# A change to a kernel

A Trainium2 kernel in raw Bass. Each change is traced through the code before it is run; then its result is given, and at the end why.

## The inputs

The reference program's inputs, by name, type and shape:

~~~text
x: float32 [625, 768]
src: int32 [10000]
dst: int32 [10000]
edge_type_4: int32 [10000]
L0_gnn_W1: float32 [4, 768, 768]
L0_gnn_root1: float32 [768, 768]
L0_gnn_b1: float32 [768]
L0_gnn_W2: float32 [4, 768, 768]
L0_gnn_root2: float32 [768, 768]
L0_gnn_b2: float32 [768]
L0_gnn_W3: float32 [4, 768, 768]
L0_gnn_root3: float32 [768, 768]
L0_gnn_b3: float32 [768]
L1_gnn_W1: float32 [768, 768]
L1_gnn_b1: float32 [768]
L1_gnn_W2: float32 [768, 768]
L1_gnn_b2: float32 [768]
L2_gnn_W1: float32 [768, 1024]
L2_gnn_a_src1: float32 [4, 256]
L2_gnn_a_dst1: float32 [4, 256]
L2_gnn_b1: float32 [1024]
L2_gnn_g1: float32 [1024]
L2_gnn_be1: float32 [1024]
L2_gnn_Wr1: float32 [768, 1024]
L2_gnn_br1: float32 [1024]
L2_gnn_W2: float32 [1024, 768]
L2_gnn_a_src2: float32 [1, 768]
L2_gnn_a_dst2: float32 [1, 768]
L2_gnn_b2: float32 [768]
L2_gnn_g2: float32 [768]
L2_gnn_be2: float32 [768]
L2_gnn_Wr2: float32 [1024, 768]
L2_gnn_br2: float32 [768]
L3_gnn_W1: float32 [768, 768]
L3_gnn_a_src1: float32 [8, 96]
L3_gnn_a_dst1: float32 [8, 96]
L3_gnn_b1: float32 [768]
L3_gnn_W2: float32 [768, 768]
L3_gnn_a_src2: float32 [1, 768]
L3_gnn_a_dst2: float32 [1, 768]
L3_gnn_b2: float32 [768]
~~~

## The kernel

This version passes the check below. Parts that the changes do not touch are left out, as marked.

~~~python
from contextlib import ExitStack
import concourse.bass as bass
from concourse import mybir
F32 = mybir.dt.float32
F32R = mybir.dt.float32r
BF16 = mybir.dt.bfloat16
FP16 = mybir.dt.float16
I32 = mybir.dt.int32
I16 = mybir.dt.int16
ALU = mybir.AluOpType
ACT = mybir.ActivationFunctionType
N = 625
D = 768
E = 10000
BP = 125
NB = N // BP
KC = D // 128
HW = 384
NREL = 4
RLAYERS = 3
PAIR_BASE = 4096
ET = E // BP
SWEEP = 27
CHUNKS = -(-ET // SWEEP)
ETP = SWEEP * CHUNKS
HID = 1024
HEADS2, C2 = 4, 256
HEADS3, C3 = 8, 96
WRING = 10
OH_RING = 3
RAW = 5
NEG = -1.0e30
LN_EPS = 1e-5
SLOPE = 0.2
L0_CHUNKS = 2 * KC * (NREL + 1)
PIECES1 = [(0, 384), (384, 384), (768, 256)]
PIECES = [(0, 384), (384, 384)]
K8 = HID // 128
def gemm_chunks(k, pieces):
    return k * len(pieces)
# ... lines 41 to 44 left out
NCHUNKS = BASE_L3 + 2 * gemm_chunks(KC, PIECES)
READ_ROWS = {(3, 0): 0, (4, 0): 1, (2, 1): 0}
ACT_SPLITS = (BASE_L2 + WRING - 1) // WRING * WRING
AHEAD = WRING - 1
# ... lines 49 to 75 left out
    def rows_col(self, h):
        return 2 * 512 if self.index == 2 and h == 0 else 5 * 512
    def free_count(self, i):
        last = [j for j in range(i) if self.banks[j] == self.banks[i]]
        return self.gemm0 + last[-1] + 1 if last else 0
    def used_count(self, h, k):
        return self.used0 + h * NB + k + 1 - h // self.per_group
# ... lines 83 to 86 left out
class Memory:
    def __init__(self, nc):
        base = (nc.sbuf_base + 63) // 64 * 64
        def at(name, shape, dt, offset):
            return nc.alloc_sbuf_tensor_at(name, shape, dt, offset=base + offset)
# ... lines 92 to 98 left out
        xn = x + 30016
        ah = xn + D * NB * 4
        al = ah + 50016
# ... lines 102 to 104 left out
        tail = bias + 9216
# ... lines 106 to 109 left out
        self.xh = at("xT_hi", [128, KC, N], F32R, x)
        self.xl = at("xT_lo", [128, KC, N], F32R, x + 15008)
        self.xn = at("x_nat", [128, NB, D], F32, xn)
        self.ah = at("adj_hi", [128, NREL, NB, N], F32R, ah)
        self.al = at("adj_lo", [128, NREL, NB, N], F32R, al)
        self.cnt = at("edge_counts", [128, NREL, NB, N], F32, al)
        self.ctot = at("counts_all", [128, NB, N], I16, ci)
        self.hh = at("h_hi", [128, 2, HW], F32R, h)
        self.hl = at("h_lo", [128, 2, HW], F32R, h + 2 * HW * 4)
        self.bias0 = at("rgcn_bias", [128, RLAYERS, D], F32, bias)
        self.sweep = at("sweep_sums", [128, 2, NB, N], I32, ah)
        self.odd = at("sweep_odd", [128, 2, N], I32, ah + 25024)
        self.oh_src = at("onehot_src", [128, OH_RING, N], BF16, ah + 30080)
        self.oh_dst = at("onehot_dst", [128, OH_RING, N], BF16, ah + 35136)
        self.iota = at("iota", [128, N], FP16, ah + 40192)
        edges = ah + 41472
        self.edges_i = at("edges_int", [128, 3, ET], I32, edges)
        self.src_f = at("src_f", [128, ETP], F32, edges + 960)
        self.dst_f = at("dst_f", [128, ETP], F32, edges + 1312)
        self.typ_f = at("typ_f", [128, ETP], F32, edges + 1664)
        self.val_f = at("val_f", [128, ETP], F32, edges + 2016)
        self.tmp_f = at("tmp_f", [128, ETP], F32, edges + 2368)
        self.dstp_f = at("dst_of_pair", [128, 2, ETP], F32, edges + 2720)
        self.inv = at("inv_degree", [128, NREL, N], F32, ah + 37504 + 2016)
        self.stats = at("ln_stats", [128, NB, 2, 6], F32, small)
        self.mv = at("ln_mean_var", [128, NB, 2], F32, small + 256)
        self.std = at("ln_std", [128, NB], F32, small + 320)
        self.dinv = at("gcn_dinv", [128, NB], F32, small + 384)
        self.deg = at("gcn_deg", [128, NB], F32, small + 448)
        self.xres = at("x_residual", [128, NB, D], F32, ah)
        self.ch = at("gcn_counts_hi", [128, NB, N], F32R, ah + 15360)
        self.cl = at("gcn_counts_lo", [128, NB, N], F32R, ah + 27904)
        self.cf = at("gcn_counts", [128, NB, N], F32, ah + 56416)
        self.bias1 = at("gcn_bias", [128, 2, D], F32, bias)
        self.diag = at("mask_diagonal", [128, BP], F32, ah + 68928)
        self.feat = at("features", [128, 1028 * NB], F32, ah + 15360)
        self.resid = at("residual_product", [128, NB, HID], F32, ah + 35936)
        self.prob = at("probs", [128, 5, N], F32, ah + 56416)
        self.score = at("scores", [128, 3, N], F32, ah + 68928)
# ... lines 149 to 165 left out
def program(nc, x, src, dst, etype, weights, rgcn_bias, gcn_bias, vec, out):
    ctx = ExitStack()
    with ctx:
        nc.disable_value_cache = True
        mem = Memory(nc)
        ps = ctx.enter_context(nc.psum_tensor("psum", [128, 8 * 512], F32))
        def sem(name):
            return ctx.enter_context(nc.semaphore(name))
# ... lines 174 to 187 left out
        adj_scaled = sem("adj_scaled")
        adj_hi_ready = sem("adj_hi_ready")
        adj_lo_ready = sem("adj_lo_ready")
# ... lines 191 to 202 left out
        out_done = sem("out_done")
        out_read = sem("out_read")
# ... lines 205 to 220 left out
        UNITS = 2 * NB
        T_L1 = UNITS * (1 + RLAYERS)
        H_LAYER = 2 * NREL * NB
        H_L1 = RLAYERS * H_LAYER
        TAIL = N - 512
        SWEEP_BANKS = [(5, 512, N), (6, 512, N)] + [(m, 0, 512) for m in range(NB)]
        XRES_AT, BIAS1_AT = 175, 190
        MASK_HALVES = ((0, 3 * BP), (3 * BP, N))
        def bank(b, a=0, e=512, p=BP):
            return ps[0:p, b * 512 + a:b * 512 + e]
        def rows(t, m, a, e):
            return t[0:BP, m, a:e]
        def nodes(m):
            return slice(m * BP, (m + 1) * BP)
        def unit(k, m, i):
            return [(c, m) for c in range(i * (k // 2), (i + 1) * (k // 2))]
        def unit_out(t, u):
            return t[:, u[0][0]:u[-1][0] + 1, nodes(u[0][1])]
        def unit_in(b, u):
            return ps[:, b * 512:b * 512 + len(u) * BP].rearrange("p (c n) -> p c n", c=len(u))
        def unit_bank(m, i):
            return 5 + (2 * m + i) % 3
# ... lines 243 to 264 left out
        T_Q = [T_L1 + (1 + i) * UNITS for i in range(4)]
        def score_pieces(off):
            for m in range(NB):
                a, e = off + m * BP, off + (m + 1) * BP
                cut = -(-(a + 1) // 512) * 512
                for p, q in ((a, min(e, cut)), (cut, e)):
                    if q > p:
                        yield m, p, q, p - a, q - a
        def feat(q, m, h0=0, h1=None):
            v = mem.feat[0:BP, 0:NB * q.heads * q.w].rearrange("p (m h w) -> p m h w", m=NB, h=q.heads)
            return v[:, m, h0:q.heads if h1 is None else h1, 0:q.c]
        def feat_flat(q, m, a, e):
            v = mem.feat[0:BP, 0:NB * q.heads * q.w].rearrange("p (m n) -> p m n", m=NB)
            return v[:, m, a:e]
        def features_of(q, piece):
            a, width = piece
            h, out = a // q.c, []
            while h * q.c < a + width:
                p, e = max(a, h * q.c), min(a + width, (h + 1) * q.c)
                out.append((h, p - h * q.c, e - h * q.c, p - a))
                h += 1
            return out
        def in_steps(*stages):
            for step in range(NB + max(lag for _, lag in stages)):
                for stage, lag in stages:
                    if 0 <= step - lag < NB:
                        stage(step - lag)
        @block.sync
        def _(sp):
            for i, v in enumerate((src, dst, etype)):
                sp.dma_start(mem.edges_i[0:BP, i, :], v.rearrange("(p t) -> p t", t=ET)).then_inc(edges_loaded, 16)
            sp.dma_start(mem.xn[0:BP, :, :], x.rearrange("(m p) d -> p m d", p=BP)).then_inc(x_loaded, 16)
            sp.dma_start(mem.bias0[0:BP, :, :].rearrange("p l d -> p (l d)"),
                         rgcn_bias.rearrange("(a l) d -> a (l d)", a=1).to_broadcast([BP, RLAYERS * D])
                         ).then_inc(bias_loaded, 16)
            def load(c, slot, first=False):
                if not first:
                    sp.wait_ge(w_lo_ready, c - RAW + 1)
                sp.dma_start(mem.raw[:, slot, :], weights[bass.ds(c, 1), :, :].rearrange("a p n -> p (a n)")
                             ).then_inc(raw_loaded[slot], 16)
            for c in range(RAW):
                load(c, c, first=True)
            with sp.Fori(1, XRES_AT // RAW) as i:
                for slot in range(RAW):
                    load(i * RAW + slot, slot)
            sp.wait_ge(agg_used, (2 * RLAYERS - 1) * (NREL * NB - 1) + 2 * NB)
            sp.dma_start(mem.xres[0:BP, :, :], x.rearrange("(m p) d -> p m d", p=BP)).then_inc(res_loaded, 16)
            with sp.Fori(XRES_AT // RAW, BIAS1_AT // RAW) as i:
                for slot in range(RAW):
                    load(i * RAW + slot, slot)
            sp.wait_ge(out_read, 10 * RLAYERS)
            sp.dma_start(mem.bias1[0:BP, :, :].rearrange("p l d -> p (l d)"),
                         gcn_bias.rearrange("(a l) d -> a (l d)", a=1).to_broadcast([BP, 2 * D])
# ... lines 318 to 329 left out
        def _(pool):
# ... lines 331 to 338 left out
            for r in (2, 3, 0, 1):
                nc.gpsimd.memset(mem.cnt[:, r, :, :], 0.0).then_inc(zeroed, 1)
            def split(c, slot, raw_slot, turn, first=False):
                if not first:
                    pool.wait_ge(w_used, c - WRING + 1)
                pool.wait_ge(raw_loaded[raw_slot], 16 * turn)
                pool.sem_inc(pool_turn, 1)
                nc.gpsimd.tensor_copy(mem.wh[:, slot, :], mem.raw[:, raw_slot, :]).then_inc(w_hi_ready, 1)
                pool.wait_ge(w_hi_ready, c + 1)
                nc.gpsimd.tensor_tensor(mem.wl[:, slot, :], mem.raw[:, raw_slot, :],
                                        mem.wh[:, slot, :].bitcast(F32), ALU.subtract).then_inc(w_lo_ready, 1)
            for c in range(WRING):
                split(c, c, c % RAW, c // RAW + 1, first=True)
            def split_loop(c0, c1):
                with pool.Fori(c0 // WRING, c1 // WRING) as i:
                    for j in range(WRING):
                        split(i * WRING + j, j, j % RAW, i * (WRING // RAW) + j // RAW + 1)
            def split_lo(c0, c1):
                for c in range(c0, c1):
                    pool.wait_ge(w_hi_ready, c + 1)
                    nc.gpsimd.tensor_tensor(mem.wl[:, c % WRING, :], mem.raw[:, c % RAW, :],
                                            mem.wh[:, c % WRING, :].bitcast(F32), ALU.subtract).then_inc(w_lo_ready, 1)
            split_loop(WRING, ACT_SPLITS)
            split_lo(ACT_SPLITS, Q0.end + AHEAD)
            pool.wait_ge(gemm_read, Q0.gemm0 + len(Q0.banks))
            pool.wait_ge(params_loaded, 16 * 4)
            for m in range(NB):
                r = mem.resid[0:BP, m, :]
                nc.gpsimd.tensor_tensor(r, r, mem.par[3][0:BP, :], ALU.add).then_inc(bias_added, 1)
            split_lo(Q0.end + AHEAD, Q1.end + AHEAD)
            pool.wait_ge(gemm_read, Q1.gemm0 + len(Q1.banks))
            pool.wait_ge(params_loaded, 16 * (6 + 4))
            for m in range(NB):
                r = mem.resid[0:BP, m, 0:D]
                nc.gpsimd.tensor_tensor(r, r, mem.par[3][0:BP, 0:D], ALU.add).then_inc(bias_added, 1)
                pool.wait_ge(bias_added, NB + 2 * m + 1)
                nc.gpsimd.tensor_tensor(r, r, mem.xres[0:BP, m, :], ALU.add).then_inc(bias_added, 1)
            split_lo(Q1.end + AHEAD, Q2.end + AHEAD)
            split_lo(Q2.end + AHEAD, NCHUNKS)
            pool.wait_ge(params_loaded, 16 * 18)
            for m in range(NB):
                r = mem.xres[0:BP, m, :]
                nc.gpsimd.tensor_tensor(r, r, mem.par[1][0:BP, 0:D], ALU.add).then_inc(res_biased, 1)
        @block.scalar
        def _(act):
            def turn_hi(u0, k, dst_hi, func, m):
                for i in range(2):
                    act.wait_ge(turned, u0 + (2 * m + i + 1))
                    u = unit(k, m, i)
                    nc.scalar.activation(unit_out(dst_hi, u), unit_in(unit_bank(m, i), u), func
                                         ).then_inc(xT_hi_ready, 1)
            def read_sweep(done, free, s):
                for j, (b, a, e) in enumerate(SWEEP_BANKS):
                    act.wait_ge(sweep_done, done + j + 1)
                    if j == 0:
                        act.wait_ge(decoded, free + 1)
                    if b == 5:
                        o, i = mem.sweep[0:BP, s, 0:4, 512:N], bank(5, 0, 4 * TAIL).rearrange("p (m n) -> p m n", m=4)
                    elif b == 6:
                        o, i = mem.sweep[0:BP, s, 4, 512:N], bank(6, 0, TAIL)
                    else:
                        o, i = mem.sweep[0:BP, s, b, 0:512], bank(b)
                    nc.scalar.activation(o, i, ACT.Copy).then_inc(sweep_read, 1)
            def h_hi(i, slot, scale=None):
                act.wait_ge(h_done, i + 1)
                if scale is None:
                    nc.scalar.activation(mem.hh[0:BP, slot, :], bank(5 + slot, 0, HW), ACT.Copy
                                         ).then_inc(h_hi_ready, 1)
                else:
                    nc.scalar.activation(mem.hh[0:BP, slot, :], bank(5 + slot, 0, HW), ACT.Copy, scale=scale
                                         ).then_inc(h_hi_ready, 1)
            for m in range(NB):
                turn_hi(0, KC, mem.xh, ACT.Copy, m)
            act.sem_inc(sweep_read, 1)
            with act.Fori(0, CHUNKS) as c:
                read_sweep(c * 14, c * 40, 0)
                read_sweep(c * 14 + 7, c * 40 + 20, 1)
            act.wait_ge(decoded, CHUNKS * 40 + 20 + 1)
            nc.scalar.activation(mem.ctot[0:BP, :, :], mem.cnt[0:BP, 0, :, :], ACT.Copy).then_inc(ctot_begun, 1)
            for r in range(NREL):
                act.wait_ge(adj_scaled, r + 1)
                nc.scalar.activation(mem.ah[0:BP, r, :, :], mem.cnt[0:BP, r, :, :], ACT.Copy).then_inc(adj_hi_ready, 1)
            with act.Fori(0, RLAYERS - 1) as l:
                for i in range(H_LAYER):
                    h_hi(l * H_LAYER + i, i % 2)
                for m in range(NB):
                    turn_hi(l * UNITS + UNITS, KC, mem.xh, ACT.Relu, m)
            for i in range(H_LAYER):
                h_hi((RLAYERS - 1) * H_LAYER + i, i % 2)
            def std(n):
                def stage(m):
                    act.wait_ge(var_ready[n], m + 1)
                    t = mem.std[0:BP, m:m + 1]
                    nc.scalar.activation(t, t, ACT.Sqrt).then_inc(std_ready[n], 1)
                return stage
            def norm(n, source, dest):
                def stage(m):
                    act.wait_ge(shift_ready[n], m + 1)
                    nc.scalar.activation(dest(m), source(m), ACT.Identity, bias=mem.shift[0:BP, m:m + 1],
                                         scale=mem.std[0:BP, m:m + 1]).then_inc(normed[n], 1)
                return stage
            def hi(t, k, dst, func=ACT.Copy):
                return lambda m: turn_hi(t, k, dst, func, m)
            def x_nat(m):
                return mem.xn[0:BP, m, :]
            def x_res(m):
                return mem.xres[0:BP, m, :]
            def gcn_hi(m):
                if m == 0:
                    act.wait_ge(out_read, RLAYERS * 10)
                nc.scalar.activation(mem.ch[0:BP, m, :], mem.cf[0:BP, m, :], ACT.Copy).then_inc(gcn_hi_ready, 1)
            def degree_root(m):
                if m == 0:
                    act.wait_ge(gdeg_ready, 1)
                    nc.scalar.activation(mem.deg[0:BP, :], mem.deg[0:BP, :], ACT.Sqrt).then_inc(gsqrt_ready, 1)
# ... lines 454 to 462 left out
            def load_row(name, row, width):
                act.dma_start(row[0:BP, 0:width],
                              vec[name].rearrange("(a n) -> a n", a=1).to_broadcast([BP, width])
                              ).then_inc(params_loaded, 16)
            chunks_split = [ACT_SPLITS]
            def split_hi(end):
                for c in range(chunks_split[0], min(end, NCHUNKS)):
                    act.wait_ge(raw_loaded[c % RAW], 16 * (c // RAW + 1))
                    act.wait_ge(w_used, c - WRING + 1)
                    nc.scalar.activation(mem.wh[:, c % WRING, :], mem.raw[:, c % RAW, :], ACT.Copy
                                         ).then_inc(w_hi_ready, 1)
                chunks_split[0] = max(chunks_split[0], min(end, NCHUNKS))
# ... lines 475 to 477 left out
                def read_rows(h):
                    act.wait_ge(rows_done, q.head0 + h + 1)
                    if h >= 2:
                        act.wait_ge(exp_done, 2 * (q.head0 + h - 1) * NB)
                    a = q.rows_col(h)
                    nc.scalar.activation(mem.rows[0:BP, h % 2, :], ps[0:BP, a:a + 2 * N], ACT.Copy
                                         ).then_inc(rows_read, 1)
# ... lines 485 to 549 left out
            def q1_out(m):
                return feat_flat(Q1, m, 0, D)
# ... lines 552 to 556 left out
            def elu_exp(m):
                act.wait_ge(part_read, (Q2.group0 + 1) * NB + m + 1)
                nc.scalar.activation(mem.feat[0:BP, m * D:(m + 1) * D], mem.resid[0:BP, m, 0:D], ACT.Exp
                                     ).then_inc(elu_out, 1)
# ... lines 561 to 566 left out
        def _(dve):
            steps = [0]
            def link(ins):
                steps[0] += 1
                ins.then_inc(vchain, 1)
                dve.wait_ge(vchain, steps[0])
            def turn_lo(u0, k, dst_hi, dst_lo, relu, m):
                for i in range(2):
                    dve.wait_ge(xT_hi_ready, u0 + (2 * m + i + 1))
                    u = unit(k, m, i)
                    o, i_, h = unit_out(dst_lo, u), unit_in(unit_bank(m, i), u), unit_out(dst_hi, u).bitcast(F32)
                    if relu:
                        ins = nc.vector.scalar_tensor_tensor(o, i_, 0.0, h, ALU.max, ALU.subtract)
                    else:
                        ins = nc.vector.tensor_tensor(o, i_, h, ALU.subtract)
                    ins.then_inc(xT_lo_ready, 1)
# ... lines 583 to 618 left out
            with dve.Fori(0, CHUNKS) as c:
                for p in range(2):
                    for t in range(SWEEP):
                        n, slot = p * SWEEP + t, (p * SWEEP + t) % OH_RING
                        dve.wait_ge(onehot_used, c * (2 * SWEEP) + max(n - OH_RING + 2, 0) + 1)
                        col = bass.ds(c * SWEEP + t, 1)
                        nc.vector.tensor_scalar(mem.oh_src[0:BP, slot, :], mem.iota[0:BP, :], mem.src_f[0:BP, col],
                                                mem.val_f[0:BP, col], ALU.is_equal, ALU.mult)
                        nc.vector.tensor_scalar(mem.oh_dst[0:BP, slot, :], mem.iota[0:BP, :], mem.dstp_f[0:BP, p, col],
                                                None, ALU.is_equal).then_inc(onehot_ready, 1)
                        if 2 <= t < 22:
                            if t == 2:
                                dve.wait_ge(zeroed, 2 * p + 2)
                                dve.wait_ge(sweep_read, c * 14 + 7 * p + 1)
                            decode(1 - p, t - 2, c * 40 + (20 * p + t - 2))
            dve.wait_ge(sweep_read, CHUNKS * 14 + 1)
            for k in range(20):
                decode(1, k, CHUNKS * 40 + k)
            def row3(ap):
                return ap.unsqueeze(1).to_broadcast([BP, NB, N])
            dve.wait_ge(decoded, CHUNKS * 40 + 20 + 1)
            for r in range(NREL):
                dve.wait_ge(degree_done, r + 1)
                nc.vector.tensor_scalar(mem.inv[0:BP, r, :], ps[0:BP, r * 1024:r * 1024 + N], 1.0, None, ALU.max
                                        ).then_inc(inv_ready, 1)
            dve.wait_ge(inv_ready, NREL)
            def inverse(r):
                inv = mem.inv[0:BP, r, :]
                link(nc.vector.reciprocal(inv, inv))
            def scale(r):
                c = mem.cnt[0:BP, r, :, :]
                if r:
                    link(nc.vector.tensor_tensor(mem.ctot[0:BP, :, :], mem.ctot[0:BP, :, :], c, ALU.add))
                nc.vector.tensor_tensor(c, c, row3(mem.inv[0:BP, r, :]), ALU.mult).then_inc(adj_scaled, 1)
            def adjacency_lo(r):
                dve.wait_ge(adj_hi_ready, r + 1)
                nc.vector.tensor_tensor(mem.al[0:BP, r, :, :], mem.cnt[0:BP, r, :, :],
                                        mem.ah[0:BP, r, :, :].bitcast(F32), ALU.subtract).then_inc(adj_lo_ready, 1)
            inverse(0)
            dve.wait_ge(ctot_begun, 1)
            scale(0)
            inverse(1)
            inverse(2)
            inverse(3)
            adjacency_lo(0)
            for r in range(1, NREL):
                scale(r)
                adjacency_lo(r)
            def h_lo(i, slot, scale=None):
                dve.wait_ge(h_hi_ready, i + 1)
                o, p, h = mem.hl[0:BP, slot, :], bank(5 + slot, 0, HW), mem.hh[0:BP, slot, :].bitcast(F32)
                if scale is None:
                    nc.vector.tensor_tensor(o, p, h, ALU.subtract).then_inc(h_lo_ready, 1)
                else:
                    nc.vector.scalar_tensor_tensor(o, p, scale, h, ALU.mult, ALU.subtract).then_inc(h_lo_ready, 1)
            def x_nat(m, a=0, e=D):
                return mem.xn[0:BP, m, a:e]
            def x_res(m, a=0, e=D):
                return mem.xres[0:BP, m, a:e]
            def stat(m, f, source):
                return nc.vector.bn_stats(mem.stats[0:BP, m, f, :], source)
            def var(n, m):
                link(nc.vector.bn_aggr(mem.mv[0:BP, m, :], mem.stats[0:BP, m, :, :]))
                nc.vector.tensor_scalar(mem.std[0:BP, m:m + 1], mem.mv[0:BP, m, 1:2], LN_EPS, None, ALU.add
                                        ).then_inc(var_ready[n], 1)
            def shift(n):
                def stage(m):
                    dve.wait_ge(std_ready[n], m + 1)
                    t = mem.std[0:BP, m:m + 1]
                    link(nc.vector.reciprocal(t, t))
                    nc.vector.scalar_tensor_tensor(mem.shift[0:BP, m:m + 1], mem.mv[0:BP, m, 0:1], -1.0, t,
                                                   ALU.mult, ALU.mult).then_inc(shift_ready[n], 1)
                return stage
            def lo(t, k=KC, relu=False):
                dst = (mem.xh, mem.xl) if k == KC else (mem.xh8, mem.xl8)
                return lambda m: turn_lo(t, k, *dst, relu, m)
            def res_first_half(m, bias_row):
                link(nc.vector.tensor_tensor(x_nat(m, 0, HW), x_nat(m, 0, HW), x_res(m, 0, HW), ALU.add))
                stat(m, 0, x_nat(m, 0, HW))
                link(nc.vector.tensor_tensor(x_res(m, HW), x_res(m, HW), bias_row, ALU.add))
            dve.wait_ge(bias_loaded, 16)
            with dve.Fori(0, RLAYERS - 1) as l:
                for f in range(2):
                    for i in range(H_LAYER // 2):
                        n = f * (H_LAYER // 2) + i
                        h_lo(l * H_LAYER + n, n % 2)
                    def summed(m):
                        dve.wait_ge(out_done, l * 10 + (f * NB + m + 1))
                        nc.vector.tensor_tensor(mem.xn[0:BP, m:m + 1, f * HW:(f + 1) * HW],
                                                bank(m, 0, HW).unsqueeze(1),
                                                mem.bias0[0:BP, bass.ds(l, 1), f * HW:(f + 1) * HW],
                                                ALU.add).then_inc(out_read, 1)
                    if f == 0:
                        for m in range(NB):
                            summed(m)
                    else:
                        in_steps((summed, 0), (lo(l * UNITS + UNITS, relu=True), 2))
            l = RLAYERS - 1
            for i in range(H_LAYER // 2):
                h_lo(l * H_LAYER + i, i % 2)
            for m in range(NB):
                dve.wait_ge(out_done, l * 10 + (m + 1))
                nc.vector.tensor_tensor(x_nat(m, 0, HW), bank(m, 0, HW), mem.bias0[0:BP, l, 0:HW], ALU.add
                                        ).then_inc(out_read, 1)
            for i in range(H_LAYER // 2):
                h_lo(l * H_LAYER + H_LAYER // 2 + i, i % 2)
                if i >= H_LAYER // 2 - NB:
                    dve.wait_ge(out_read, l * 10 + NB)
                    dve.wait_ge(res_loaded, 16)
                    m = i - (H_LAYER // 2 - NB)
                    res_first_half(m, mem.bias0[0:BP, l, HW:D])
                    link(nc.vector.tensor_copy(mem.cf[0:BP, m, :], mem.ctot[0:BP, m, :]))
                    v = mem.cf[0:BP, m, nodes(m)]
                    nc.vector.tensor_tensor(v, v, mem.ident[0:BP, 0:BP], ALU.add).then_inc(loops_added, 1)
            def rgcn_out(m):
                dve.wait_ge(out_done, l * 10 + (NB + m + 1))
                nc.vector.tensor_tensor(x_nat(m, HW), bank(m, 0, HW), x_res(m, HW), ALU.add).then_inc(out_read, 1)
                dve.wait_ge(out_read, l * 10 + (NB + m + 1))
                link(stat(m, 1, x_nat(m, HW)))
                var(0, m)
            def degrees(m):
                if m == 0:
                    dve.wait_ge(gdeg_done, 1)
                    nc.vector.tensor_copy(mem.deg[0:BP, :], bank(7, 0, NB)).then_inc(gdeg_ready, 1)
            def inverse_root(m):
                if m == 0:
                    dve.wait_ge(gsqrt_ready, 1)
                    nc.vector.reciprocal(mem.dinv[0:BP, :], mem.deg[0:BP, :]).then_inc(dinv_ready, 1)
            def gcn_lo(m):
                dve.wait_ge(gcn_hi_ready, m + 1)
                nc.vector.tensor_tensor(mem.cl[0:BP, m, :], mem.cf[0:BP, m, :], mem.ch[0:BP, m, :].bitcast(F32),
                                        ALU.subtract).then_inc(gcn_lo_ready, 1)
            in_steps((rgcn_out, 0), (shift(0), 1), (degrees, 2), (lo(T_L1 - UNITS), 3), (inverse_root, 4))
            dve.wait_ge(dinv_ready, 1)
# ... lines 753 to 769 left out
            def gcn_sums(layer, f, m, plus):
                n = RLAYERS * 10 + (layer * 2 + f) * NB + m + 1
                dve.wait_ge(out_done, n)
                nc.vector.scalar_tensor_tensor(x_nat(m, f * HW, (f + 1) * HW), bank(m, 0, HW), mem.dinv[0:BP, m:m + 1],
                                               plus, ALU.mult, ALU.add).then_inc(out_read, 1)
                return n
            for layer in range(2):
                for f in range(2):
                    for i in range(NB):
# ... lines 779 to 784 left out
                        if layer == 1 and f == 1:
                            dve.wait_ge(out_read, RLAYERS * 10 + 3 * NB)
                            res_first_half(i, mem.bias1[0:BP, 1, HW:D])
                    if f == 0:
# ... lines 789 to 793 left out
            def gcn_out(m):
                n = gcn_sums(1, 1, m, x_res(m, HW))
                dve.wait_ge(out_read, n)
                link(stat(m, 1, x_nat(m, HW)))
                var(1, m)
                if m == NB - 1:
                    nc.vector.tensor_copy(mem.cnt_loop[0:BP, :, :], mem.cf[0:BP, :, :]).then_inc(counts_kept, 1)
# ... lines 801 to 826 left out
                def largest(h, m):
                    if m == 0:
                        dve.wait_ge(max_row_done, q.head0 + h + 1)
                    done = (q.head0 + h) * NB + m
                    if h or m:
                        dve.wait_ge(max_done, done)
                    nc.vector.tensor_tensor_reduce(
                        out=mem.max_scratch[0:BP, :], in0=ps[0:BP, q.rows_col(h):q.rows_col(h) + N], in1=mask[0:BP, m, :], scale=1.0,
                        scalar=-3.0e38, op0=ALU.add, op1=ALU.max, accum_out=mem.al_max[0:BP, m, h:h + 1]
                    ).then_inc(max_done, 1)
                def columns(h):
                    dve.wait_ge(max_done, (q.head0 + h + 1) * NB)
                    u, m_, d = mem.al_sum[0:BP, :, h], mem.al_max[0:BP, :, h], mem.al_dst[0:BP, :, h]
                    link(nc.vector.tensor_tensor(u, m_, d, ALU.add))
                    link(nc.vector.scalar_tensor_tensor(m_, u, SLOPE, u, ALU.mult, ALU.max))
                    nc.vector.tensor_tensor(mem.row1[0:BP, :, h], d, m_, ALU.subtract)
                    nc.vector.scalar_tensor_tensor(mem.row2[0:BP, :, h], d, SLOPE, m_, ALU.mult, ALU.subtract
                                                   ).then_inc(cols_ready, 1)
                def probs(j):
                    dve.wait_ge(top_ready, P0 + j + 1)
                    if j >= q.ring:
                        h, k = (j - q.ring) // NB, (j - q.ring) % NB
                        if k == NB - 1 and (h + 1) % q.per_group == 0:
                            dve.wait_ge(part_done, (q.group0 + h // q.per_group + 1) * NB)
                        else:
                            dve.wait_ge(prob_used, q.used_count(h, k))
                    nc.vector.scalar_tensor_tensor(mem.prob[0:BP, j % q.ring, :], mem.score[0:BP, j % 3, :], 1.0,
                                                   cnt[0:BP, j % NB, :], ALU.min, ALU.mult).then_inc(prob_ready, 1)
                def tops(j):
                    dve.wait_ge(exp_done, 2 * (P0 + j + 1))
                    t = mem.score[0:BP, j % 3, :]
                    nc.vector.scalar_tensor_tensor(t, t, 1.0, flat[0:BP, j % 2, :], ALU.min, ALU.max
                                                   ).then_inc(top_ready, 1)
                def inverse_sums(i):
                    h, a, width, off = q.groups[i][0]
                    dve.wait_ge(part_done, (q.group0 + i + 1) * NB)
                    if a + width == (h + 1) * q.w:
                        n = q.per_group
                        z = ps[0:BP, 0:NB * 512].rearrange("p (m n) -> p m n", m=NB)[:, :, width - 1::q.w][:, :, 0:n]
                        link(nc.vector.tensor_scalar(mem.z[0:BP, :, 0:n], z, 1e-16, None, ALU.add))
                        link(nc.vector.reciprocal(mem.z[0:BP, :, 0:n], mem.z[0:BP, :, 0:n]))
                def read_group(i, m):
                    for j, (h, a, width, off) in enumerate(q.groups[i]):
                        if a + width == (h + 1) * q.w:
                            width -= 1
                        b0 = a - h * (q.w - q.c)
                        ins = nc.vector.scalar_tensor_tensor(dest(m, a, b0, width), bank(m, off, off + width),
                                                             mem.z[0:BP, m, j:j + 1], bias(m, b0, width),
                                                             ALU.mult, ALU.add)
                    ins.then_inc(part_read, 1)
# ... lines 877 to 910 left out
                def out(m):
                    read_group(last, m)
                    dve.wait_ge(part_read, (q.group0 + last) * NB + m + 1)
                in_steps((out, 0), *tail)
            def in_place(q):
                return lambda m, a, b0, width: feat_flat(q, m, a, a + width)
            def row_of(t):
                return lambda m, b0, width: t[0:BP, b0:b0 + width]
            def by_heads(row):
                return row[0:BP, 0:HID].rearrange("p (h c) -> p h c", h=HEADS2)
            def q0_stats(m):
                stat(m, 0, feat(Q0, m, 0, 2))
                link(stat(m, 1, feat(Q0, m, 2, 4)))
                var(2, m)
            def q0_out(m):
                t = feat(Q0, m)
                dve.wait_ge(normed[2], m + 1)
                link(nc.vector.tensor_tensor(t, t, by_heads(mem.par[1]), ALU.mult))
                link(nc.vector.tensor_tensor(t, t, by_heads(mem.par[2]), ALU.add))
                dve.wait_ge(bias_added, m + 1)
                nc.vector.scalar_tensor_tensor(t, t, 0.0, by_heads(mem.resid[:, m, :]), ALU.max, ALU.add
                                               ).then_inc(layer_ready, 1)
            attention(Q0, row_of(mem.par[0]), mem.par[0], mem.par[1], in_place(Q0), 4, 6,
                      [(q0_stats, 0), (shift(2), 1), (q0_out, 2), (lo(T_Q[1], K8), 3)])
            def q1_stats(n):
                def stage(m):
                    stat(m, 0, feat_flat(Q1, m, 0, HW))
                    link(stat(m, 1, feat_flat(Q1, m, HW, D)))
                    var(n, m)
                return stage
            def q1_out(m):
                t = feat_flat(Q1, m, 0, D)
                dve.wait_ge(normed[3], m + 1)
                link(nc.vector.tensor_tensor(t, t, mem.par[0][0:BP, 0:D], ALU.mult))
                link(nc.vector.tensor_tensor(t, t, mem.par0b[0:BP, :], ALU.add))
                dve.wait_ge(bias_added, NB + 2 * (m + 1))
                link(nc.vector.tensor_tensor(t, t, mem.resid[0:BP, m, 0:D], ALU.add))
# ... lines 948 to 950 left out
            def elu(m):
                dve.wait_ge(elu_out, m + 1)
                e, t = mem.feat[0:BP, m * D:(m + 1) * D], mem.resid[0:BP, m, 0:D]
                link(nc.vector.tensor_scalar(e, e, 1.0, -1.0, ALU.min, ALU.add))
                nc.vector.scalar_tensor_tensor(t, t, 0.0, e, ALU.max, ALU.add).then_inc(layer_ready, 1)
# ... lines 956 to 958 left out
            def last_bias(m, b0, width):
                dve.wait_ge(res_biased, m + 1)
                return x_res(m, b0, b0 + width)
            def last_stats(m):
                stat(m, 0, x_nat(m, 0, HW))
                link(stat(m, 1, x_nat(m, HW)))
                var(5, m)
# ... lines 966 to 969 left out
        def _(pe):
            def of(t):
                return lambda m, c: t[0:BP, m, c * 128:(c + 1) * 128]
            def turn(k, column, u0, m):
                for i in range(2):
                    if 2 * m + i >= 3:
                        pe.wait_ge(xT_lo_ready, u0 + (2 * m + i - 2))
                    b = unit_bank(m, i) * 512
                    for j, (c, _) in enumerate(unit(k, m, i)):
                        ins = nc.tensor.transpose(ps[:, b + j * BP:b + (j + 1) * BP], column(m, c),
                                                  mem.ident[0:BP, 0:BP])
                    ins.then_inc(turned, 1)
            def gemm_block(o, xh, xl, m, k, c, static, width, stop, owed=False):
                for j in range(k):
                    if m == 0:
# ... lines 985 to 994 left out
                return ins
            def aggregate(adj_h, adj_l, s, slot, i, start, stop, after_gemm, free=None):
                pe.wait_ge(h_lo_ready, i + 1)
                for m in range(NB):
                    if free is not None:
                        pe.wait_ge(out_read, free + m + 1)
                    o, ah, al = bank(m, 0, HW), adj_h[0:BP, s, nodes(m)], adj_l[0:BP, s, nodes(m)]
                    ins = nc.tensor.matmul(o, ah, mem.hl[0:BP, slot, :], start=start, stop=False, skip_group_check=True)
                    if after_gemm and m == 0:
                        ins.then_inc(w_used, 1)
                    nc.tensor.matmul(o, al, mem.hh[0:BP, slot, :], start=False, stop=False, skip_group_check=True)
                    ins = nc.tensor.matmul(o, ah, mem.hh[0:BP, slot, :], start=False, stop=stop, skip_group_check=True)
                    if stop:
                        ins.then_inc(out_done, 1)
                if not stop:
                    ins.then_inc(agg_used, 1)
            def agg1(layer, f, s, after_gemm):
                n = f * NB + s
                if layer == 0 and n == 0:
                    pe.wait_ge(gcn_lo_ready, NB)
                aggregate(mem.ch, mem.cl, s, n % 2, H_L1 + layer * 2 * NB + n, s == 0, s == NB - 1, after_gemm,
                          RLAYERS * 10 + layer * 10 if s == 0 and f else None)
            pe.wait_ge(consts_ready, 2)
            pe.wait_ge(x_loaded, 16)
            for m in range(NB):
                turn(KC, of(mem.xn), 0, m)
            pe.wait_ge(xT_lo_ready, UNITS)
            pe.sem_inc(onehot_used, 1)
            with pe.Fori(0, CHUNKS) as c:
# ... lines 1024 to 1043 left out
            for m in range(NB):
                pe.wait_ge(decoded, CHUNKS * 40 + 4 * (m + 1) + 1)
                for r in range(NREL):
                    for a, e in ((0, 512), (512, N)):
                        ins = nc.tensor.matmul(ps[0:BP, r * 1024 + a:r * 1024 + e], ones, mem.cnt[0:BP, r, m, a:e],
                                               start=(m == 0), stop=(m == NB - 1))
                    if m == NB - 1:
                        ins.then_inc(degree_done, 1)
            pe.wait_ge(inv_ready, NREL)
            def root(l, f, m):
                static = f * (L0_CHUNKS // 2)
                ins = gemm_block(bank(m, 0, HW), mem.xh, mem.xl, m, KC, l * L0_CHUNKS + static, static, HW, False)
                if m == NB - 1:
                    ins.then_inc(w_used, 1)
            def relations(l, f):
                static = f * (L0_CHUNKS // 2)
                c = l * L0_CHUNKS + static
                def agg(i, after_gemm):
                    r, s = i // NB, i % NB
                    if s == 0:
                        pe.wait_ge(adj_lo_ready, r + 1)
                    n = f * (H_LAYER // 2) + i
                    aggregate(mem.ah[:, r], mem.al[:, r], s, n % 2, l * H_LAYER + n, False,
                              i == H_LAYER // 2 - 1, after_gemm)
                for i in range(H_LAYER // 2):
                    r, s = i // NB, i % NB
                    n = f * (H_LAYER // 2) + i
                    if n >= 2:
                        pe.wait_ge(h_lo_ready, l * H_LAYER + (n - 1))
                    k0 = KC * (1 + r)
                    gemm_block(bank(5 + n % 2, 0, HW), mem.xh, mem.xl, s, KC, c + k0, static + k0, HW, True
                               ).then_inc(h_done, 1)
                    if i:
                        agg(i - 1, s == NB - 1)
                agg(H_LAYER // 2 - 1, False)
            def relational(l):
                relations(l, 0)
                for m in range(NB):
                    pe.wait_ge(out_read, l * 10 + (m + 1))
                    root(l, 1, m)
                relations(l, 1)
            for m in range(NB):
                root(0, 0, m)
            with pe.Fori(0, RLAYERS - 1) as l:
                relational(l)
                def turn_out(m):
                    pe.wait_ge(out_read, l * 10 + (NB + m + 1))
                    turn(KC, of(mem.xn), l * UNITS + UNITS, m)
                def next_root(m):
                    pe.wait_ge(xT_lo_ready, l * UNITS + (UNITS + 2 * (m + 1)))
                    root(l + 1, 0, m)
                in_steps((turn_out, 0), (next_root, 2))
            relational(RLAYERS - 1)
            def turn_normed(n, u0):
                def stage(m):
                    pe.wait_ge(normed[n], m + 1)
                    turn(KC, of(mem.xres), u0, m)
                return stage
# ... lines 1102 to 1112 left out
            def mask_row(n):
                m, half = n // 2, n % 2
                if n:
                    pe.wait_ge(mask_read, n)
                a, e = MASK_HALVES[half]
                for s in range(a // BP, e // BP):
                    ins = nc.tensor.matmul(bank(7, s * BP - a, s * BP - a + BP), mem.cf[0:BP, s, nodes(m)],
                                           mem.ident[0:BP, 0:BP], start=True, stop=True)
                ins.then_inc(mask_done, 1)
            for layer in range(2):
                if layer:
                    for m in range(NB):
                        pe.wait_ge(out_read, RLAYERS * 10 + NB + m + 1)
                        turn(KC, of(mem.xn), T_L1, m)
                for f in range(2):
                    c = BASE_L1 + (layer * 2 + f) * KC
                    for s in range(NB):
# ... lines 1130 to 1132 left out
                        elif layer:
                            pe.wait_ge(xT_lo_ready, T_L1 + UNITS)
                        if layer == 0:
                            mask_row(n)
                        gemm_block(bank(5 + n % 2, 0, HW), mem.xh, mem.xl, s, KC, c, c, HW, True).then_inc(h_done, 1)
                        if s:
                            agg1(layer, f, s - 1, s == NB - 1)
                    agg1(layer, f, NB - 1, False)
            def attention(q, xh, xl, u0, turn_block):
                n = len(q.pieces)
                owed = [False]
                def first_piece(m):
                    pe.wait_ge(xT_lo_ready, u0 + 2 * (m + 1))
                    gemm_block(bank(q.banks[m], 0, q.pieces[0][1]), xh, xl, m, q.k, q.chunk, q.chunk,
                               q.pieces[0][1], True).then_inc(gemm_done, 1)
                def chunk_step(piece, j):
                    c = q.chunk + piece * q.k + j
# ... lines 1150 to 1169 left out
                def broadcast_row(t, h, off):
                    for m, p, e, a, z in score_pieces(off):
                        ins = nc.tensor.matmul(ps[0:BP, p:e], t[0:BP, m, h:h + 1].to_broadcast([BP, BP]),
                                               mem.ident[0:BP, a:z], start=True, stop=True)
                        if owed[0] and m == 0:
                            ins.then_inc(w_used, 1)
                            owed[0] = False
                    return ins
                def max_row(h):
                    pe.wait_ge(al_ready, (q.head0 + h + 1) * 2 * NB)
                    if h:
                        pe.wait_ge(rows_read, q.head0 + h)
                    elif q.index == 2:
                        pe.wait_ge(gemm_read, q.gemm0 + NB)
                    else:
                        pe.wait_ge(gemm_read, q.gemm0 + NB * n)
                    if h == 1:
                        pe.wait_ge(gemm_read, q.gemm0 + NB * n)
                    broadcast_row(mem.al_src, h, q.rows_col(h)).then_inc(max_row_done, 1)
                def rows_of(h):
                    pe.wait_ge(cols_ready, q.head0 + h + 1)
                    broadcast_row(mem.row1, h, q.rows_col(h))
                    broadcast_row(mem.row2, h, q.rows_col(h) + N).then_inc(rows_done, 1)
# ... lines 1193 to 1235 left out
            def turn_q0(m):
                pe.wait_ge(layer_ready, m + 1)
                turn(K8, lambda m, c: feat_flat(Q0, m, c // 2 * Q0.w + c % 2 * 128,
                                                c // 2 * Q0.w + c % 2 * 128 + 128), T_Q[1], m)
            attention(Q1, mem.xh8, mem.xl8, T_Q[1], turn_q0)
            attention(Q2, mem.xh, mem.xl, T_Q[2], turn_normed(4, T_Q[2]))
            def turn_q2(m):
                pe.wait_ge(layer_ready, NB + m + 1)
                turn(KC, of(mem.resid), T_Q[3], m)
            attention(Q3, mem.xh, mem.xl, T_Q[3], turn_q2)
def lay_chunks(mats):
    import numpy as np
    out = []
    for w, pieces in mats:
        for a, width in pieces:
            for k in range(w.shape[0] // 128):
                c = np.zeros((128, HW), w.dtype)
                c[:, :width] = w[k * 128:(k + 1) * 128, a:a + width]
                out.append(c)
    return out
# ... lines 1256 to 1272 left out
VECTORS = ["L2_gnn_a_src1", "L2_gnn_a_dst1", "L2_gnn_b1", "L2_gnn_g1", "L2_gnn_be1", "L2_gnn_br1",
           "L2_gnn_a_src2", "L2_gnn_a_dst2", "L2_gnn_b2", "L2_gnn_g2", "L2_gnn_be2", "L2_gnn_br2",
           "L3_gnn_a_src1", "L3_gnn_a_dst1", "L3_gnn_b1", "L3_gnn_a_src2", "L3_gnn_a_dst2", "L3_gnn_b2"]
def kernel(**inputs):
# ... lines 1277 to 1290 left out
    aps = [nc.dram_tensor(name, a.shape, mybir.dt.from_np(a.dtype), kind="ExternalInput").ap()
           for name, a in arrays.items()]
    out = nc.dram_tensor("out_dram", (N, D), F32, kind="ExternalOutput").ap()
# ... lines 1294 to 1297 left out
~~~

## The check

Each version is built for the chip and then run in the instruction-level simulator with its race detector on. The run must end, and the outputs must be finite and agree with the reference within bounds. A version can fail by a data race, a semaphore race, a deadlock, NaN or inf, wrong values, a read of memory that it has not written, or a refusal by the build. The simulator fills memory that was never written with NaN and refuses most reads of bytes that still belong to an earlier tile. The race detector takes semaphore waits and drains, with what follows from them, as order. Queue order serves between TensorE's matmuls and transposes, except in the row-tile case below; on another engine it does not order a compute instruction's write after an earlier compute instruction's read, whatever the distance. It also counts as data races, when nothing orders them, two engines on one PSUM bank and 32-partition quadrant, reads included; two matmuls from different row tiles of one tiling mode into one bank and quadrant; and two Pool instructions in which different Q7 cores both read or both write the same 16 partitions, the cores being counted from each operand's start partition. A wait on an engine's compute instruction covers its earlier compute instructions. Most reads of SBUF or PSUM bytes last written under another tensor's name are refused, padding included.

## Change 1, to the kernel above

~~~diff
--- before.py
+++ after.py
@@ -284,6 +284,9 @@
                 out.append((h, p - h * q.c, e - h * q.c, p - a))
                 h += 1
             return out
+        def blocks_at(step):
+            t = [0, 1] if step == 0 else [step + 1] if step + 1 < (NREL - 1) * NB else []
+            return [(1 + i // NB, i % NB) for i in t]
         def in_steps(*stages):
             for step in range(NB + max(lag for _, lag in stages)):
                 for stage, lag in stages:
@@ -415,10 +418,20 @@
                 read_sweep(c * 14 + 7, c * 40 + 20, 1)
             act.wait_ge(decoded, CHUNKS * 40 + 20 + 1)
             nc.scalar.activation(mem.ctot[0:BP, :, :], mem.cnt[0:BP, 0, :, :], ACT.Copy).then_inc(ctot_begun, 1)
-            for r in range(NREL):
-                act.wait_ge(adj_scaled, r + 1)
-                nc.scalar.activation(mem.ah[0:BP, r, :, :], mem.cnt[0:BP, r, :, :], ACT.Copy).then_inc(adj_hi_ready, 1)
-            with act.Fori(0, RLAYERS - 1) as l:
+            def adjacency_hi(r, m):
+                act.wait_ge(adj_scaled, r * NB + m + 1)
+                nc.scalar.activation(mem.ah[0:BP, r, m, :], mem.cnt[0:BP, r, m, :], ACT.Copy).then_inc(adj_hi_ready, 1)
+            for m in range(NB):
+                adjacency_hi(0, m)
+            for i in range(H_LAYER // 2):
+                h_hi(i, i % 2)
+                for r, m in blocks_at(i):
+                    adjacency_hi(r, m)
+            for i in range(H_LAYER // 2, H_LAYER):
+                h_hi(i, i % 2)
+            for m in range(NB):
+                turn_hi(UNITS, KC, mem.xh, ACT.Relu, m)
+            with act.Fori(1, RLAYERS - 1) as l:
                 for i in range(H_LAYER):
                     h_hi(l * H_LAYER + i, i % 2)
                 for m in range(NB):
@@ -642,28 +655,26 @@
                 nc.vector.tensor_scalar(mem.inv[0:BP, r, :], ps[0:BP, r * 1024:r * 1024 + N], 1.0, None, ALU.max
                                         ).then_inc(inv_ready, 1)
             dve.wait_ge(inv_ready, NREL)
-            def inverse(r):
-                inv = mem.inv[0:BP, r, :]
+            def inverse(r, a=0, e=N):
+                inv = mem.inv[0:BP, r, a:e]
                 link(nc.vector.reciprocal(inv, inv))
-            def scale(r):
-                c = mem.cnt[0:BP, r, :, :]
+            def scale(r, m):
+                c = mem.cnt[0:BP, r, m, :]
                 if r:
-                    link(nc.vector.tensor_tensor(mem.ctot[0:BP, :, :], mem.ctot[0:BP, :, :], c, ALU.add))
-                nc.vector.tensor_tensor(c, c, row3(mem.inv[0:BP, r, :]), ALU.mult).then_inc(adj_scaled, 1)
-            def adjacency_lo(r):
-                dve.wait_ge(adj_hi_ready, r + 1)
-                nc.vector.tensor_tensor(mem.al[0:BP, r, :, :], mem.cnt[0:BP, r, :, :],
-                                        mem.ah[0:BP, r, :, :].bitcast(F32), ALU.subtract).then_inc(adj_lo_ready, 1)
+                    link(nc.vector.tensor_tensor(mem.ctot[0:BP, m, :], mem.ctot[0:BP, m, :], c, ALU.add))
+                nc.vector.tensor_tensor(c, c, mem.inv[0:BP, r, :], ALU.mult).then_inc(adj_scaled, 1)
+            def adjacency_lo(r, m):
+                dve.wait_ge(adj_hi_ready, r * NB + m + 1)
+                nc.vector.tensor_tensor(mem.al[0:BP, r, m, :], mem.cnt[0:BP, r, m, :],
+                                        mem.ah[0:BP, r, m, :].bitcast(F32), ALU.subtract).then_inc(adj_lo_ready, 1)
             inverse(0)
             dve.wait_ge(ctot_begun, 1)
-            scale(0)
+            for m in range(NB):
+                scale(0, m)
             inverse(1)
+            for m in range(NB):
+                adjacency_lo(0, m)
             inverse(2)
-            inverse(3)
-            adjacency_lo(0)
-            for r in range(1, NREL):
-                scale(r)
-                adjacency_lo(r)
             def h_lo(i, slot, scale=None):
                 dve.wait_ge(h_hi_ready, i + 1)
                 o, p, h = mem.hl[0:BP, slot, :], bank(5 + slot, 0, HW), mem.hh[0:BP, slot, :].bitcast(F32)
@@ -697,22 +708,36 @@
                 stat(m, 0, x_nat(m, 0, HW))
                 link(nc.vector.tensor_tensor(x_res(m, HW), x_res(m, HW), bias_row, ALU.add))
             dve.wait_ge(bias_loaded, 16)
-            with dve.Fori(0, RLAYERS - 1) as l:
-                for f in range(2):
-                    for i in range(H_LAYER // 2):
-                        n = f * (H_LAYER // 2) + i
-                        h_lo(l * H_LAYER + n, n % 2)
-                    def summed(m):
-                        dve.wait_ge(out_done, l * 10 + (f * NB + m + 1))
-                        nc.vector.tensor_tensor(mem.xn[0:BP, m:m + 1, f * HW:(f + 1) * HW],
-                                                bank(m, 0, HW).unsqueeze(1),
-                                                mem.bias0[0:BP, bass.ds(l, 1), f * HW:(f + 1) * HW],
-                                                ALU.add).then_inc(out_read, 1)
-                    if f == 0:
-                        for m in range(NB):
-                            summed(m)
-                    else:
-                        in_steps((summed, 0), (lo(l * UNITS + UNITS, relu=True), 2))
+            def rgcn_sums(l, f):
+                def stage(m):
+                    dve.wait_ge(out_done, l * 10 + (f * NB + m + 1))
+                    nc.vector.tensor_tensor(mem.xn[0:BP, m:m + 1, f * HW:(f + 1) * HW], bank(m, 0, HW).unsqueeze(1),
+                                            mem.bias0[0:BP, bass.ds(l, 1), f * HW:(f + 1) * HW], ALU.add
+                                            ).then_inc(out_read, 1)
+                return stage
+            def second_half(l):
+                for i in range(H_LAYER // 2, H_LAYER):
+                    h_lo(l * H_LAYER + i, i % 2)
+                in_steps((rgcn_sums(l, 1), 0), (lo(l * UNITS + UNITS, relu=True), 2))
+            waiting = []
+            for i in range(H_LAYER // 2):
+                h_lo(i, i % 2)
+                for r, m in waiting:
+                    adjacency_lo(r, m)
+                waiting = blocks_at(i)
+                for r, m in waiting:
+                    scale(r, m)
+                if i < NB:
+                    inverse(NREL - 1, i * BP, (i + 1) * BP)
+            for m in range(NB):
+                rgcn_sums(0, 0)(m)
+            second_half(0)
+            with dve.Fori(1, RLAYERS - 1) as l:
+                for i in range(H_LAYER // 2):
+                    h_lo(l * H_LAYER + i, i % 2)
+                for m in range(NB):
+                    rgcn_sums(l, 0)(m)
+                second_half(l)
             l = RLAYERS - 1
             for i in range(H_LAYER // 2):
                 h_lo(l * H_LAYER + i, i % 2)
@@ -1061,7 +1086,7 @@
                 def agg(i, after_gemm):
                     r, s = i // NB, i % NB
                     if s == 0:
-                        pe.wait_ge(adj_lo_ready, r + 1)
+                        pe.wait_ge(adj_lo_ready, (r + 1) * NB)
                     n = f * (H_LAYER // 2) + i
                     aggregate(mem.ah[:, r], mem.al[:, r], s, n % 2, l * H_LAYER + n, False,
                               i == H_LAYER // 2 - 1, after_gemm)
~~~

### Trace

1. The hunks, in the diff's order.
   - `blocks_at(step)`: new Python helper giving (r, m) pairs for relations 1 to 3.
   - ACT: `adjacency_hi` becomes per block (r, m), writing `ah[r, m]` from `cnt[r, m]`. Relation 0 goes first and the others are placed inside layer 0's `h_hi` steps. Layer 0 is peeled and the loop is now `Fori(1, RLAYERS - 1)`. Semaphores are `adj_scaled` and `adj_hi_ready`.
   - DVE: `inverse` takes a column range; `scale` and `adjacency_lo` are per block. Buffers are `inv`, `ctot`, `cnt`, `al`, `ah`; semaphores are `vchain`, `adj_scaled`, `adj_hi_ready`, `adj_lo_ready`.
   - DVE layer 0: peeled, with `adjacency_lo`, `scale` and pieces of `inverse(3)` after each `h_lo`. The sums move into `rgcn_sums` and `second_half`.
   - PE: `adj_lo_ready` wait becomes `(r + 1) * NB`.

2. `blocks_at` by hand, with NREL = 4 and NB = 5, so the limit is 15.
   - Step 0 gives t = 0, 1, that is (1,0) and (1,1).
   - Step 1 gives (1,2), step 3 gives (1,4), step 8 gives t = 9, (2,4).
   - Step 9 gives (3,0), step 12 gives t = 13, (3,3), and step 13 gives t = 14, (3,4).
   - Steps 14 to 19 give nothing.
   All 15 blocks occur once, in rising order, so with relation 0 the k-th increment of `adj_scaled` and of `adj_hi_ready` belongs to block r * 5 + m, matching `r * NB + m + 1`.

3. Can ACT, DVE and PE lock each other in layer 0? ACT at step i does `h_hi(i)` and then waits `adj_scaled` for the step's blocks. DVE at step i does `h_lo(i)`, the previous step's `adjacency_lo`, then this step's `scale`.
   - Trip 0: `h_lo(0)` needs `h_hi_ready` 1, which ACT gives before it waits `adj_scaled` 6. DVE then scales (1,0) and (1,1), reaching 7.
   - Trip 4: `adjacency_lo(1,4)` brings `adj_lo_ready` to 10. PE's `agg(5)` runs in its i = 6 trip and needs 10.
   - Trip 9: `adjacency_lo(2,4)` gives 15, needed by `agg(10)` in trip 11.
   - Trip 14: `adjacency_lo(3,4)` gives 20, needed by `agg(15)` in trip 16.
   - PE issues the i-th gemm before `agg(i - 1)`, gated by `h_lo_ready` n - 1, so `h_done` 15 does not depend on `agg(15)`.
   No cycle appears.

4. Is `inv[3]` reciprocal before use? Its five 125-column pieces run at i = 0 to 4, each through `link`. `scale(3,0)` first runs at i = 9. `inverse(1)` and `inverse(2)` are linked before the loop. As values go, these are ready.

5. `cnt` and `al` share an offset. Does `adjacency_lo(r, m)` destroy counts still needed? It writes `al[r, m]` only over `cnt[r, m]`, after ACT's read is covered by `adj_hi_ready`. The raw count went into `ctot` earlier in `scale`, through `link` before the in-place multiply. Blocks do not overlap across (r, m), since both tensors have the same shape and element size. For r = 0, `ctot_begun` is waited before `scale(0, m)`.

6. `inv` and `ah` also share space. `self.inv = at("inv_degree", [128, NREL, N], F32, ah + 37504 + 2016)` starts at ah + 39520. Each relation takes 2500 bytes:
   - inv[0] 39520 to 42020, inv[1] 42020 to 44520, inv[2] 44520 to 47020, inv[3] 47020 to 49520.
   `ah` has 12500 bytes per relation, 2500 per block. Relations 0 to 2 end at 37500, below `inv`. Relation 3:
   - ah[3,0] 37500 to 40000, ah[3,1] 40000 to 42500, ah[3,2] 42500 to 45000, ah[3,3] 45000 to 47500, ah[3,4] 47500 to 50000.
   Previously, all of relation 3 was scaled before any `ah[3]` byte was written, because one `adj_scaled` increment covered the whole relation. Does the per-block form keep that?

7. Blocks (3,0), (3,1), (3,2) cover inv[0], inv[1] and part of inv[2], all finished: the last read of inv[2] is `scale(2,4)` at step 8. Block (3,3) covers 45000 to 47500, which takes in 47020 to 47500, the first 480 bytes of inv[3], 120 columns.

8. Who still reads inv[3] after that? DVE at i = 12 runs `scale(3,3)`, bringing `adj_scaled` to 19. ACT at step 12 waits `adj_scaled` 3 * 5 + 3 + 1 = 19 and writes `ah[3,3]`, raising `adj_hi_ready` to 19. DVE at i = 13 runs `h_lo(13)`, then `adjacency_lo(3,3)` after `dve.wait_ge(adj_hi_ready, 19)`, then `scale(3,4)`: `nc.vector.tensor_tensor(c, c, mem.inv[0:BP, r, :], ALU.mult)` over all 625 columns of inv[3]. Columns 0 to 119 now hold bytes of `adj_hi`.

9. Is this a race or an ordered bad read? The ACT write follows `scale(3,3)` by `adj_scaled` 19, and the reciprocals were linked earlier. The read in `scale(3,4)` follows the write by the wait on `adj_hi_ready` 19 ahead of it on DVE. Every pair is ordered, so no race is reported here. The read is of bytes last written under the name `adj_hi`, taken through `inv_degree`, which the check refuses, on every schedule. Were it allowed, those 120 columns of block (3,4) would be scaled by adjacency values.

10. Could anything stop the run before DVE's trip 13?
   - Banks: `inv_ready` is waited before `root(0, 0, m)` overwrites the degree banks, as printed. The new ACT and DVE adjacency work touches SBUF only; the Trainium skill's PSUM page makes bank and quadrant collisions concern PSUM operands alone.
   - `scale` and `adjacency_lo` operands are [125, 625] in SBUF starting at partition 0, so the vector page's hang between inputs in different quadrants does not arise.
   - PE reads `ah[r]` and `al[r]` only after all five blocks of r, and for relation 3 that is after trip 14.

11. The rest of layer 0 and the peeled loops. `rgcn_sums(0, 0)` waits `out_done` m + 1; `second_half(0)` uses `h_lo(20..39)`, then `lo(UNITS)`. ACT pairs with `h_hi(20..39)` and `turn_hi(UNITS, ...)`. The loop from 1 to 2 covers l = 1 with the same counts as before. `bass.ds(0, 1)` with a plain integer has the form already used for `weights[bass.ds(c, 1), ...]`. Nothing disagrees.

12. Weighing. The waits, counts and bank use hold, and the semaphore users are unchanged in number. Parts of `__init__`, `gemm_block` and `decode` are left out, but the two offsets and the two access orders that decide are printed. The fault in steps 7 to 9 is certain on every schedule: `scale(3,4)` reads inv[3] after `adjacency_hi(3,3)` has written over its first 480 bytes. The forecast is a refused read of another tensor's data, with wrong values behind it and a race ruled out by the `adj_hi_ready` wait.

Verdict before the run: it reads memory that it has not written, or goes out of bounds (chance of passing: 3 in 100).

### Result

The version read memory that it had not written, or went out of bounds.

~~~text
RuntimeError: Attempt to read data for sbuf tensor inv_degree_76 (id: 33) accessed memory that's potentially conflicting with
  - adj_hi_57 (line 91, 
~~~

## Trying a fix

Step 9 found it: `inv_degree_76` is the tensor read, `adj_hi_57` the conflicting one; the message is cut at "line 91, ". A repair must keep `ah[3,3]`, ending at 47500, off inv[3]. Starting `inv` at ah + 40000 does that without delaying any block.

~~~diff
--- before.py
+++ after.py
@@ -131,5 +131,5 @@
         self.tmp_f = at("tmp_f", [128, ETP], F32, edges + 2368)
         self.dstp_f = at("dst_of_pair", [128, 2, ETP], F32, edges + 2720)
-        self.inv = at("inv_degree", [128, NREL, N], F32, ah + 37504 + 2016)
+        self.inv = at("inv_degree", [128, NREL, N], F32, ah + 40000)
         self.stats = at("ln_stats", [128, NB, 2, 6], F32, small)
         self.mv = at("ln_mean_var", [128, NB, 2], F32, small + 256)
~~~

inv[3] now takes 47500 to 50000, exactly the bytes of `ah[3,4]`, which ACT writes only after `scale(3,4)` has read them. Blocks (3,1) to (3,3) cover inv[0] to inv[2], already finished. The end at 50000 stays below `al` at 50016, and the edge buffers underneath are done before `inv` is written. The small risks are a left-out tensor in the 480 bytes newly covered, or another fault hidden behind this one; a pass is likely. Chance of passing: 88 in 100.

The patched version passed the check.

The patched version passed, which bears the cause out and shows no second fault that the check sees; it was not run on a chip. The patch cures the fault: of the blocks of `ah`, only `ah[3,4]`, written after `scale(3,4)`, now covers `inv[3]`. It adds no wait and keeps every block of the change. It gives up only slack: 16 bytes remain before `al`, and `inv[3]`, as long as it lies on `ah`, must start at `ah + 47500` or above while the order of the blocks stays as it is. The word "must" in the try was too strict: running `scale(3,4)` before ACT writes `ah[3,3]`, with `adjacency_lo(3,3)` moved behind it on DVE, would protect the same bytes without moving `inv`. No other place needs mending.

## Why change 1 failed

Bytes that two tensors share may be written under the second name only after the last read of what they hold under the first. It applies here through the overlay of `inv` on `ah`, printed in `Memory`. Before the change, a single `scale(3)` protected it: one `adj_scaled` increment covered all five blocks before any `ah[3]` byte was written.

A chip would be harmed too, by the code's own order and offsets: 120 columns of block (3,4) would be multiplied by adjacency values (not run).

The trace in hindsight. The forecast was right. Steps 6 to 9 decided it: the 480 shared bytes and the write of `ah[3,3]` ahead of `scale(3,4)` both recount correctly.

In step 12, "the semaphore users are unchanged in number" holds of the engines but is false of the increments: `adj_scaled`, `adj_hi_ready` and `adj_lo_ready` each go from 4 increments to 20. The counts still match, as steps 2 and 3 show.

The result bears out step 9's choice of a refused read over a race. The run ended at this read, so the later layers of step 11 are shown to pass only by the patched version, whose patch moves one offset and leaves those lines alone. No deciding step rested on left-out lines.

To carry over. When one step over a whole tensor is split into blocks, and writes of some blocks now come before reads for others, add up the byte ranges of every tensor overlaid on the output, and check that what the bytes each block covers hold under the other name has had its last read before that block is written.
